# Reordered diagonal-block and row matmuls of the attention scores in PSUM, per-half semaphores everywhere, and a shifted scatter schedule

A Trainium2 kernel in raw Bass, reviewed for correctness before it was run.

## The reference

~~~python
import numpy as np
import jax
import jax.numpy as jnp
def _softmax(x, axis=-1):
    return jax.nn.softmax(x, axis=axis)
def _gelu(x):
    return jax.nn.gelu(x, approximate=True)
def _silu(x):
    return jax.nn.silu(x)
def _sigmoid(x):
    return jax.nn.sigmoid(x)
def _layernorm(x, axis=-1, eps=1e-05):
    m = jnp.mean(x, axis=axis, keepdims=True)
    v = jnp.var(x, axis=axis, keepdims=True)
    return (x - m) / jnp.sqrt(v + eps)
def _scatter_add(tgt, idx, src, axis=0):
    return tgt.at[idx].add(src)
def _segment_sum(src, seg, n):
    return jax.ops.segment_sum(src, seg, n)
kernel_name = 'mk_seq_postln_d1_jaxref_r4_88f30e'
def setup_inputs(seed: int=0):
    np.random.seed(seed)
    _w = jnp.asarray
    def _L0_attn_setup():
        import jax, jax.numpy as jnp
        import numpy as np
        import math
        DIM = 256
        NUM_HEADS = 16
        HEAD_DIM = DIM // NUM_HEADS
        MAX_BIAS = 8.0
        SCALE = HEAD_DIM ** (-0.5)
        def _alibi_slopes(n):
            def pow2(n):
                start = 2.0 ** (-2.0 ** (-(math.log2(n) - 3)))
                return [start * start ** i for i in range(n)]
            if math.log2(n).is_integer():
                return pow2(n)
            c = 2 ** math.floor(math.log2(n))
            return pow2(c) + _alibi_slopes(2 * c)[0::2][:n - c]
        def _rotate_half(t):
            t1, t2 = jnp.split(t, 2, axis=-1)
            return jnp.concatenate([-t2, t1], axis=-1)
        key = jax.random.key(seed)
        k1, k2, k3, k4 = jax.random.split(key, 4)
        B, N, C = (2, 512, DIM)
        x = jax.random.normal(k1, (B, N, C), dtype=jnp.float32)
        qkv_w = jax.random.normal(k2, (3 * C, C), dtype=jnp.float32) * C ** (-0.5)
        proj_w = jax.random.normal(k3, (C, C), dtype=jnp.float32) * C ** (-0.5)
        proj_b = jax.random.normal(k4, (C,), dtype=jnp.float32) * 0.01
        slopes = jnp.asarray(np.array(_alibi_slopes(NUM_HEADS), dtype=np.float32))
        return {'x': x, 'qkv_w': qkv_w, 'proj_w': proj_w, 'proj_b': proj_b, 'slopes': slopes}
    _L0_attn_in = _L0_attn_setup()
    def _L0_ffn_setup():
        import jax, jax.numpy as jnp
        import numpy as np
        E = 8
        K = 2
        key = jax.random.key(seed)
        ks = jax.random.split(key, 8)
        B, T, d = (4, 512, 256)
        h = 4 * d // E
        s = 0.02
        X = jax.random.normal(ks[0], (B, T, d), jnp.float32)
        routing_W = jax.random.normal(ks[1], (E, d), jnp.float32) * s
        expert_bias = jnp.zeros((E,), jnp.float32)
        sW1 = jax.random.normal(ks[2], (d, h), jnp.float32) * s
        sb1 = jnp.zeros((h,), jnp.float32)
        sW2 = jax.random.normal(ks[3], (h, d), jnp.float32) * s
        sb2 = jnp.zeros((d,), jnp.float32)
        rW1 = jax.random.normal(ks[4], (E, d, h), jnp.float32) * s
        rb1 = jnp.zeros((E, h), jnp.float32)
        rW2 = jax.random.normal(ks[5], (E, h, d), jnp.float32) * s
        rb2 = jnp.zeros((E, d), jnp.float32)
        return dict(X=X, routing_W=routing_W, expert_bias=expert_bias, sW1=sW1, sb1=sb1, sW2=sW2, sb2=sb2, rW1=rW1, rb1=rb1, rW2=rW2, rb2=rb2)
    _L0_ffn_in = _L0_ffn_setup()
    _d = {'L0_attn_x': _L0_attn_in['x'], 'L0_attn_qkv_w': _L0_attn_in['qkv_w'], 'L0_attn_proj_w': _L0_attn_in['proj_w'], 'L0_attn_proj_b': _L0_attn_in['proj_b'], 'L0_attn_slopes': _L0_attn_in['slopes'], 'L0_ffn_routing_W': _L0_ffn_in['routing_W'], 'L0_ffn_expert_bias': _L0_ffn_in['expert_bias'], 'L0_ffn_sW1': _L0_ffn_in['sW1'], 'L0_ffn_sb1': _L0_ffn_in['sb1'], 'L0_ffn_sW2': _L0_ffn_in['sW2'], 'L0_ffn_sb2': _L0_ffn_in['sb2'], 'L0_ffn_rW1': _L0_ffn_in['rW1'], 'L0_ffn_rb1': _L0_ffn_in['rb1'], 'L0_ffn_rW2': _L0_ffn_in['rW2'], 'L0_ffn_rb2': _L0_ffn_in['rb2']}
    _x0 = _d['L0_attn_x']
    _d['L0_attn_x'] = jax.random.normal(jax.random.fold_in(jax.random.key(seed), 1), (16, 512, 256), dtype=_x0.dtype)
    del _x0
    return _d
def reference(L0_attn_x, L0_attn_qkv_w, L0_attn_proj_w, L0_attn_proj_b, L0_attn_slopes, L0_ffn_routing_W, L0_ffn_expert_bias, L0_ffn_sW1, L0_ffn_sb1, L0_ffn_sW2, L0_ffn_sb2, L0_ffn_rW1, L0_ffn_rb1, L0_ffn_rW2, L0_ffn_rb2):
    def _L0_attn_ref(x, qkv_w, proj_w, proj_b, slopes):
        import jax, jax.numpy as jnp
        import numpy as np
        import math
        DIM = 256
        NUM_HEADS = 16
        HEAD_DIM = DIM // NUM_HEADS
        MAX_BIAS = 8.0
        SCALE = HEAD_DIM ** (-0.5)
        def _alibi_slopes(n):
            def pow2(n):
                start = 2.0 ** (-2.0 ** (-(math.log2(n) - 3)))
                return [start * start ** i for i in range(n)]
            if math.log2(n).is_integer():
                return pow2(n)
            c = 2 ** math.floor(math.log2(n))
            return pow2(c) + _alibi_slopes(2 * c)[0::2][:n - c]
        def _rotate_half(t):
            t1, t2 = jnp.split(t, 2, axis=-1)
            return jnp.concatenate([-t2, t1], axis=-1)
        B, N, C = x.shape
        H, D = (NUM_HEADS, HEAD_DIM)
        qkv = (x @ qkv_w.T).reshape(B, N, 3, H, D).transpose(2, 0, 3, 1, 4)
        q, k, v = (qkv[0], qkv[1], qkv[2])
        inv_freq = 1.0 / 10000.0 ** (jnp.arange(0, D, 2, dtype=jnp.float32) / D)
        freqs = jnp.arange(N, dtype=jnp.float32)[:, None] * inv_freq[None, :]
        sin = jnp.tile(jnp.sin(freqs), (1, 2))
        cos = jnp.tile(jnp.cos(freqs), (1, 2))
        q = q * cos + _rotate_half(q) * sin
        k = k * cos + _rotate_half(k) * sin
        attn = jnp.einsum('bhqd,bhkd->bhqk', q, k) * SCALE
        pos = jnp.arange(N, dtype=jnp.float32)
        diff = pos[None, :] - pos[:, None]
        diff = jnp.where(diff > 0, 0.0, diff)
        alibi = diff[None, :, :] * slopes[:, None, None] * MAX_BIAS
        attn = attn + alibi[None]
        w = jax.nn.softmax(attn, axis=-1)
        out = jnp.einsum('bhqk,bhkd->bhqd', w, v)
        out = out.transpose(0, 2, 1, 3).reshape(B, N, C)
        return out @ proj_w.T + proj_b
    def _L0_ffn_ref(X, routing_W, expert_bias, sW1, sb1, sW2, sb2, rW1, rb1, rW2, rb2):
        import jax, jax.numpy as jnp
        import numpy as np
        E = 8
        K = 2
        B, T, d = X.shape
        shared = jax.nn.silu(X @ sW1 + sb1) @ sW2 + sb2
        logits = jnp.einsum('btd,ed->bte', X, routing_W) + expert_bias
        activation = jnp.sqrt(jax.nn.softplus(logits))
        top_vals, top_idx = jax.lax.top_k(activation, K)
        combine = jnp.sum(jax.nn.one_hot(top_idx, E, dtype=X.dtype) * top_vals[..., None], axis=-2)
        Xf = X.reshape(-1, d)
        cf = combine.reshape(-1, E)
        hdn = jax.nn.silu(jnp.einsum('nd,edh->enh', Xf, rW1) + rb1[:, None, :])
        y = jnp.einsum('enh,ehd->end', hdn, rW2) + rb2[:, None, :]
        routed = jnp.einsum('ne,end->nd', cf, y).reshape(B, T, d)
        return shared + routed
    x = L0_attn_x
    x = _layernorm(x + _L0_attn_ref(x, L0_attn_qkv_w, L0_attn_proj_w, L0_attn_proj_b, L0_attn_slopes), axis=-1)
    x = _layernorm(x + _L0_ffn_ref(x, L0_ffn_routing_W, L0_ffn_expert_bias, L0_ffn_sW1, L0_ffn_sb1, L0_ffn_sW2, L0_ffn_sb2, L0_ffn_rW1, L0_ffn_rb1, L0_ffn_rW2, L0_ffn_rb2), axis=-1)
    return x
_drawn_inputs = setup_inputs
def setup_inputs(seed=0):
    import zlib
    import numpy as np
    out = dict(_drawn_inputs(seed))
    spreads = {'L0_ffn_expert_bias': (0.0, 0.1),
     'L0_ffn_sb1': (0.0, 0.732),
     'L0_ffn_sb2': (0.0, 0.1),
     'L0_ffn_rb1': (0.0, 0.501),
     'L0_ffn_rb2': (0.0, 0.1)}
    factors = {'L0_attn_proj_b': 4.119}
    for name, (base, spread) in spreads.items():
        noise = np.random.default_rng([zlib.crc32(name.encode()), seed]).standard_normal(out[name].shape)
        drawn = base * np.exp(spread * noise) if base else spread * noise
        out[name] = jnp.asarray(drawn.astype(out[name].dtype))
    for name, factor in factors.items():
        out[name] = (out[name] * factor).astype(out[name].dtype)
    return out
~~~

## The kernel before

This version passed the check below.

Parts that the change does not touch are left out, as marked.

~~~python
from contextlib import ExitStack
import numpy as np
import concourse.bass as bass
from concourse import mybir
ALU = mybir.AluOpType
ACT = mybir.ActivationFunctionType
F32 = mybir.dt.float32
BF16 = mybir.dt.bfloat16
F16 = mybir.dt.float16
F32R = mybir.dt.float32r
U32 = mybir.dt.uint32
AX = mybir.AxisListType.X
NB, T, C = 16, 512, 256
H, D = 16, 16
E = 8
NC = NB * 32
LAG = 14
APART = tuple(range(32))
PV = (1, 3)
EPS = 1e-5
NBOUND = 7
SWAP = [(i // 16) * 16 + (i % 16 + 8) % 16 for i in range(32)]
QK = ((-23, -22), (-18, -17), (-11, -7), (-5, -1))
SHUFFLE = (2, 2, 2, 5)
ROPE = (1, 1, 1, 2, 2)
PARTS_OUT = 5
V = ((11, 12), (17, 19))
XT_LOAD = -41
X_LOAD = 43
ASSEMBLE = -4
M_SPLIT, M_OUT, M_IN = (-1, -1, 2)
EVAC = 24
SUMS_OUT, SUMS_IN, RECIP, REC_OUT, REC_IN, SCALE = (1, 2, 5, 5, 6, 8)
PAIR = 9
BIASX, LAST_BIASX = 56, 48
PROJ = ((61, 61), (62, 65))
RESIDUAL = (61, 65)
VAR1 = 66
NORM1 = (68, 68)
TURN = (69, 71)
ROUTE = 72
LOGITS = 73
LOGITS_ADD = 73
TOP2 = (74, 75)
RANK = 77
PLACE = 77
TABLE = (77, 78, 79, 80, 81, 82)
SCATTER = (78, 79, 80, 81, 82, 83, 84, 84)
UP = (76, 77)
GATE = 85
DOWN = (87, 88)
BASE_OUT = 97
EXPS = 76
SOFTPLUS = (78, 99)
POW = 104
LAST_EXPS, LAST_SOFTPLUS, LAST_POW = (76, (77, 78), 79)
LOADB, TURNB, UPB, GATEB, DOWNB, STOREB = (-3, 0, 1, 2, 3, 4)
GROUPS = (6, 6, 2)
BLOCKS_AT = ((90, 4.0, 25, 252, 4.0), (92, 2.0, 27, 148, 2.0), (104, 1.25, 15, 128, 3.0))
FINALS_AT = ((278, 13, 6, 356, 13), (158, 7, 6, 214, 7), (138, 4, 2, 300, 6))
DENSE = 2
DENSE_AT = ((96, 1.75), (80, 1))
LOADD, GATED, DOWND = (-16, 1, 2)
WEIGHTS, VAR3, NORM3, OUTD = (-1, 24, 26, 27)
BASE_IN, GATHER, ADD, VAR2, NORM2, OUT = range(6)
FINAL_STEPS = ((-1, (1, 2, 2, 4), (3, 4, 5, 6), 6, 8, 9), (2, (0, 1, 3, 4), (6, 7, 8, 9), 9, 10, 11))
LATE, PREP, PADS = (14, (21, 23, 25, 27), 43)
WARM = (5, 6, 4, 4, 5)
NG = 3
NX = 4
LEAD = D - 1
FIRST, LAST = -36, NC + 200
SPARSE = NB - DENSE
ROWS = 256
REGION = ROWS + 512 * max(GROUPS)
ALL_GROUPS = GROUPS + (1,) * DENSE
GROUP_OF = [g for g, n in enumerate(ALL_GROUPS) for _ in range(n)]
LAST_OF = [sum(ALL_GROUPS[:g + 1]) - 1 for g in range(len(ALL_GROUPS))]
NBLOCKS = [4 * n + E - 1 for n in GROUPS]
FIRST_BLOCK = [sum(NBLOCKS[:g]) for g in range(len(GROUPS) + 1)]
JMAX, TMAX = max(NBLOCKS), 2 * max(GROUPS)
BLOCK_OF = {32 * LAST_OF[g] + (at + int(j * per) if j < n else at2 + int((j - n) * per2)): FIRST_BLOCK[g] + j
            for g, (at, per, n, at2, per2) in enumerate(BLOCKS_AT) for j in range(NBLOCKS[g])}
FINAL_OF = {32 * LAST_OF[g] + (at + int(k * per) if k < n else at2 + int((k - n) * per2)): LAST_OF[g] + 1 - GROUPS[g] + k
            for g, (at, per, n, at2, per2) in enumerate(FINALS_AT) for k in range(GROUPS[g])}
NGG, NGL = 3, 9
FIRST_LATE = 4 * GROUPS[0]
DENSE_OF = {32 * (SPARSE + k) + at + int(x * per): E * k + x for k, (at, per) in enumerate(DENSE_AT) for x in range(E)}
BANK = ([(("down", j), DOWN[j], DOWN[j]) for j in range(2)] + [(("qk", i), QK[i][0], QK[i][-1]) for i in range(4)]
# ... lines 90 to 93 left out
BANKB = [(("downb", 0), DOWNB), (("upb", 0), UPB), (("turnb", 0), TURNB)]
def due(s, at):
    b, r = divmod(s - at, 32)
    return b if r == 0 and 0 <= b < NB else -1
def group_due(s, at, last):
    b = due(s, at)
    if b in LAST_OF and b < SPARSE:
        return LAST_OF.index(b)
    b = due(s, last)
    return LAST_OF.index(b) if b >= SPARSE else -1
def loads(first, ahead, after):
    at = {n: s for s, n in first.items()}
    slots = {}
    for n in sorted(at):
        slots.setdefault(max([at[n] + ahead] + ([at[n - 4] + after] if n > 3 else [])), []).append(n)
    return slots
LOAD_BLOCKS, LOAD_EXPERTS = loads(BLOCK_OF, LOADB, DOWNB), loads(DENSE_OF, LOADD, DOWND)
def block_due(s, at):
    return BLOCK_OF.get(s - at, -1)
def final_due(s, step, t=0):
    for kind, steps in enumerate(FINAL_STEPS):
        at = steps[step][t] if step in (GATHER, ADD) else steps[step]
        b = FINAL_OF.get(s - at, -1)
        if b >= 0 and (b >= GROUPS[0]) == (kind == 1):
            return b
    return -1
def gathered(k):
    if k < FIRST_LATE:
        return k % NGG, k // NGG + 1
    i, n = (k - FIRST_LATE) % NGL, (k - FIRST_LATE) // NGL + 1
    return i, n + (len(range(i, FIRST_LATE, NGG)) if i < NGG else 0)
def dense_due(s, at):
    return DENSE_OF.get(s - at, -1)
def last_due(s, at):
    return next((k for k in range(DENSE) if s == 32 * (SPARSE + k) + DENSE_AT[k][0] + at), -1)
def bank_uses():
    left, uses, G = [0] * NG, [0] * NG, {}
    for s in range(FIRST, LAST):
        order = [(job, due(s, at), s + end - at) for job, at, end in BANK
                 if 0 <= due(s, at) < (SPARSE if job[0] == "rank" else NB)]
        order += [(("upd", 0), dense_due(s, 0), s)] if dense_due(s, 0) >= 0 else []
        order += [(job, block_due(s, at), s) for job, at in BANKB if block_due(s, at) >= 0]
        for job, n, end in order:
# ... lines 137 to 143 left out
def _build(nc, ctx, A, out):
    def sb(name, shape, dt=F32):
        return ctx.enter_context(nc.sbuf_tensor(name, shape, dt))
    def ps(name, shape, dt=F32):
        return ctx.enter_context(nc.psum_tensor(name, shape, dt))
    def dr(name, shape, dt):
        return nc.dram_tensor(name, shape, dt, kind="Internal").ap()
    def sem(name):
        return ctx.enter_context(nc.semaphore(name))
    qa = [sb(f"qa{i}", [128, 2, T]) for i in range(4)]
    ka = [sb(f"ka{i}", [128, 2, T]) for i in range(4)]
    ee = sb("ee", [128, 2, 7, T])
    vv = [sb(f"vv{i}", [128, LEAD + 4 * (D + 1) + 1, H]) for i in range(2)]
    xT = [sb(f"xT{i}", [128, 2, T]) for i in range(2)]
# ... lines 158 to 173 left out
    idf = sb("idf", [128, 128])
    tri = sb("tri", [128, 4, 128], BF16)
    mAB = sb("mAB", [128, 2, 8, 64], BF16)
    sl = sb("sl", [128, H])
    slb = sb("slb", [128, H], BF16)
    slp = sb("slp", [128, 7, H])
    slc = sb("slc", [128, 1])
    negm = sb("negm", [128, 2, 4, 4])
    mp = sb("mp", [128, 2, 2, 2, 2, 4])
    mT = sb("mT", [128, 2, 32])
# ... lines 184 to 289 left out
    G = bank_uses()
    SETS = 6
    GROUP_OF_BLOCK = [g for g, n in enumerate(NBLOCKS) for _ in range(n)]
# ... lines 293 to 308 left out
    def query_rows(e, g, some):
        q_ = d_part[g // 4 % 2][0, 4 * (g % 4):4 * (g % 4) + 4]
        for a in some:
# ... lines 312 to 315 left out
            r0 = 64 * a + 32
            e.dma_start(qa[g % 4][r0:r0 + 16, :, :], q_[a::2, :, 1, :].rearrange("a d t -> d a t")).then_inc(qk_in[g % 4], 16)
    block = ctx.enter_context(nc.Block())
    @block.sync
    def _(e):
# ... lines 321 to 334 left out
        def parts_out(b, i):
# ... lines 336 to 340 left out
            e.dma_start(d_part[b % 2][side].rearrange("h d p t -> (h d) p t")[128 * half_:128 * half_ + 128],
                        parts_q if 4 * b + i == 1 else parts[:, :, :]).then_inc(p_w if 4 * b + i else p_k0, 16)
        def key_rows(g):
            k_ = d_part[g // 4 % 2][1, 4 * (g % 4):4 * (g % 4) + 4]
            for c in range(2):
                r0 = 64 * c
                e.dma_start(ka[g % 4][r0:r0 + 32, :, :], k_[c::2].rearrange("a d p t -> (d p) a t")).then_inc(qk_in[g % 4], 16)
                e.dma_start(ka[g % 4][r0 + 32:r0 + 48, :, :], k_[c::2, :, 0, :].rearrange("a d t -> d a t")
                            ).then_inc(qk_in[g % 4], 16)
        def assemble(g):
            if g > 3:
                e.wait_ge(s_t, 16 * (g - 3))
            if g == 1:
                e.wait_ge(s_bias2, 4)
# ... lines 355 to 418 left out
        def load_expert(n):
            x = n % E
            if n > 3:
                e.wait_ge(s_yd, n - 3)
            else:
                e.wait_ge(rb_w, 32)
                e.wait_ge(g_full[bk("v", 1, NB - 1)], full("v", 1, NB - 1))
# ... lines 426 to 445 left out
        for s in range(FIRST, LAST):
            if (g := (s - M_OUT) // 8 - 1) >= 0 and (s - M_OUT) % 8 == 0 and g < 4 * NB:
                m_out(g)
            if (g := (s - M_IN) // 8 - 1) >= 0 and (s - M_IN) % 8 == 0 and g < 4 * NB:
                m_rows_in(g)
            for g in range(4):
# ... lines 452 to 494 left out
            for i in range(4):
                if (b := due(s, QK[i][-1] + SHUFFLE[i] + PARTS_OUT)) >= 0:
                    parts_out(b, i)
                    if 4 * b + i == 1:
                        e.wait_ge(p_k0, 16)
                        key_rows(0)
            if (g := (s - ASSEMBLE) // 8) >= 0 and (s - ASSEMBLE) % 8 == 0 and g < 4 * NB:
                assemble(g)
            if (b := due(s, XT_LOAD)) > 1:
# ... lines 504 to 507 left out
                base_out(b)
            for n in LOAD_EXPERTS.get(s, ()):
                load_expert(n)
            if (k := last_due(s, OUTD)) >= 0:
                e.wait_ge(s_od, k + 1)
                e.dma_start(out[SPARSE + k].rearrange("(t p) c -> p t c", p=128), x1[(SPARSE + k) % 2][:, :, :]
                            ).then_inc(out_d, 16)
            if (b := final_due(s, BASE_IN)) >= 0:
                base_in(b)
        for i in range(2):
            e.wait_ge(out_w[i], 16 * ((SPARSE + 1 - i) // 2))
        e.wait_ge(out_d, 16 * DENSE)
    @block.tensor
    def _(e):
        def warm(n):
            for _ in range(n):
                e.matmul(pT[:, 0, 0:C], zb[:, 0:128], zb[:, 0:C], start=True, stop=True)
        def score_wait(s):
            if s == 0:
                warm(WARM[3])
                e.wait_ge(p_w, 16)
                warm(WARM[4])
            g = s // 8
            e.wait_ge(qk_in[g % 4], group_in(g))
            if s == 0:
                e.wait_ge(l_tri, 32)
                e.wait_ge(s_slope, 4)
        def score_rows(s, k):
            if s > 0:
                e.wait_ge(s_max, 2 * (s - 1) + k + 1)
            g, i, t, hh = s // 8, (s // 4) % 2, 2 * (s % 2) + k, (s // 2) % 2
            r = slice(64 * hh, 64 * hh + 62)
            e.matmul(pS[:, k, :], qa[g % 4][r, i, t * 128:t * 128 + 128].bitcast(F32R),
                     ka[g % 4][r, i, :].bitcast(F32R), start=True, stop=False)
        def score_block(s, k, a):
            i, t, hh = (s // 4) % 8, 2 * (s % 2) + k, (s // 2) % 2
            r, c0 = slice(64 * hh, 64 * hh + 64), t * 128 + 64 * a
            last = e.matmul(pS[:, k, c0:c0 + 64], tri[r, a, :], mAB[r, 1, i, :], start=False, stop=(a == 1))
            if a == 1:
                last.then_inc(s_s, 1)
        def turned_wait(d):
            g = d // 8
            e.wait_ge(m_in[g % 2], 32 * (g // 2 + 1))
        def turned_rows(d, k):
            if d > 0:
                e.wait_ge(s_exp, 2 * (d - 1) + k + 1)
            g, kt, i, hh = d // 8, 2 * (d // 4 % 2) + k, d % 2, d // 2 % 2
            r = slice(64 * hh, 64 * hh + 64)
            e.matmul(pT[:, k, :], ka[g % 4][r, i, kt * 128:kt * 128 + 128].bitcast(F32R),
                     qa[g % 4][r, i, :].bitcast(F32R), start=True, stop=False)
        def turned_block(d, k, a):
            kt, i, hh = 2 * (d // 4 % 2) + k, 2 * (d // 8 % 4) + d % 2, d // 2 % 2
            r, c0 = slice(64 * hh, 64 * hh + 64), kt * 128 + 64 * a
            last = e.matmul(pT[:, k, c0:c0 + 64], tri[r, 2 + a, :], mAB[r, 0, i, :], start=False, stop=(a == 1))
            if a == 1:
                last.then_inc(s_t, 1)
        def beside(p, s, k):
            g, i, t, hh = s // 8, (s // 4) % 2, 2 * (s % 2) + k, (s // 2) % 2
            r = slice(64 * hh, 64 * hh + 62)
            e.matmul(p[:, k, :], qa[g % 4][r, i, t * 128:t * 128 + 128].bitcast(F32R),
                     ka[g % 4][r, i, :].bitcast(F32R), start=True, stop=True)
        def weighted_values(w, k):
            g, b = w // 2, w // 8
            if k == 0:
                e.wait_ge(s_exp, 8 * w + 8)
                e.wait_ge(g_free[bk("v", w % 2, b)], full("v", w % 2, b))
                if w % 2 == 0 and g > 0:
                    e.wait_ge(s_ev, g)
            kt = 2 * (w % 2) + k
            for hh in range(4):
                h = (g % 4) * 4 + hh
                r0, m = ((LEAD + 1, D + 1), (0, 32))[g % 2]
                last = e.matmul(pV[32 * hh:32 * hh + m, :], vv[b % 2][:, 17 * kt + r0:17 * kt + r0 + m, h],
                                ee[:, k, (4 * w + 2 * (hh % 2) + hh // 2) % 7, :], start=(kt == 0), stop=(kt == 3))
            if k == 1:
                last.then_inc(s_pv, 1)
        def bank(job, i, b):
            n = G[(job, i), b][1]
            if n:
                e.wait_ge(g_free[bk(job, i, b)], n)
            return pG[bk(job, i, b)]
        def qk(b, i, c):
            half_, side = i // 2, 1 - i % 2
            col = side * 256 + half_ * 128
            if c == 0:
                if b == 0 and i > 1:
                    warm(WARM[i - 1])
                bank("qk", i, b)
                e.wait_ge(l_xT, 16 * (b + 1))
                if b == 0 and side == 0:
                    e.wait_ge(s_qscale, half_ + 1)
                if b == 0 and side == 1:
                    e.wait_ge((l_k0, l_qkv)[half_], (16, 32)[half_])
            last = e.matmul(pG[bk("qk", i, b)][:, :], wqkv[:, c, col:col + 128], xT[b % 2][:, c, :],
# ... lines 602 to 646 left out
        def rank(b):
            p = bank("rank", 0, b)
            e.wait_ge(s_both, b + 1)
            e.matmul(p[:, 0:32], before[:, 0, :], both[:, :, :].rearrange("p t e -> p (t e)"), start=True, stop=False,
                     skip_group_check=True)
            for n in (3, 2, 1):
                e.matmul(p[:, 32 - 8 * n:32], before[:, 1, :], both[:, 0:n, :].rearrange("p t e -> p (t e)"),
                         start=False, stop=(n == 1), skip_group_check=True)
            for t in range(4):
                last = e.matmul(p[:, 32:40], before[:, 1, :], both[:, t, :], start=False, stop=(t == 3),
                                skip_group_check=True)
            last.then_inc(g_full[bk("rank", 0, b)], 1)
        def up(b, c):
# ... lines 660 to 666 left out
        def down(b, j):
# ... lines 668 to 672 left out
            for k in range(2):
                t = 2 * j + k
                e.matmul(p[:, k * C:(k + 1) * C], hs[:, t * 128:t * 128 + 128], w2[:, :], start=True, stop=False)
                last = e.matmul(p[:, k * C:(k + 1) * C], on2[:, :].bitcast(F32R), sb2[:, :].bitcast(F32R),
                                start=False, stop=True)
            last.then_inc(g_full[bk("down", j, b)], 1)
        def turn_block(q):
            p = bank("turnb", 0, q)
            e.wait_ge(xg_in[q % NX], 16 * (q // NX + 1))
            for k in range(2):
                for c in range(2):
                    c0 = c * ROWS + k * 128
                    last = e.transpose(p[:, c0:c0 + 128], xg[q % NX][:, k, c * 128:c * 128 + 128], idf[:, :])
            last.then_inc(g_full[bk("turnb", 0, q)], 1)
        def up_block(q):
# ... lines 688 to 694 left out
        def down_block(q):
            p = bank("downb", 0, q)
            e.wait_ge(s_hb, q + 1)
            for k in range(2):
                e.matmul(p[:, k * C:(k + 1) * C], zbb[q % 2][:, k * 128:k * 128 + 128], wb[q % 4][:, 256:512],
                         start=True, stop=False)
                last = e.matmul(p[:, k * C:(k + 1) * C], on2[:, :].bitcast(F32R), rb2[q % 4][:, :].bitcast(F32R),
                                start=False, stop=True)
            last.then_inc(g_full[bk("downb", 0, q)], 1)
        def up_expert(n):
            b = SPARSE + n // E
            p = bank("upd", 0, n)
            e.wait_ge(wbd_in[n % 4], 32 * (n // 4 + 1))
            if n % E == 0:
                for i in range(2):
                    e.wait_ge(g_free[bk("turn", i, b)], full("turn", i, b))
            for c in range(2):
                last = e.matmul(p[:, :], wbd[n % 4][:, c * 128:c * 128 + 128], x1T[b % 2][:, c, :],
                                start=(c == 0), stop=(c == 1))
            last.then_inc(g_full[bk("upd", 0, n)], 1)
        def down_expert(n):
            e.wait_ge(s_hd, n + 1)
            if n < 2:
                e.wait_ge((s_max, s_exp)[n], 2 * NC)
            else:
                e.wait_ge(s_acc, n - 1)
            for t in range(4):
                p = (pS, pT)[n % 2][:, t // 2, (t % 2) * C:(t % 2) * C + C]
                e.matmul(p, zbd[n % 2][:, t * 128:t * 128 + 128], wbd[n % 4][:, 256:512], start=True, stop=False)
                last = e.matmul(p, on2[:, :].bitcast(F32R), rbd[n % 4].bitcast(F32R), start=False, stop=True)
            last.then_inc(s_yd, 1)
        def pair(s):
            d = s - LAG
            if 0 <= s < NC:
                score_wait(s)
            if 0 <= d < NC:
                turned_wait(d)
            apart = s % 32 in APART
            for k in range(2):
                if 0 <= s < NC:
                    score_rows(s, k)
                if 0 <= d < NC:
                    turned_rows(d, k)
                if 0 <= s < LAG:
                    beside(pT, s ^ 2, k)
                if NC <= s < NC + LAG:
                    if s == NC:
                        e.wait_ge(s_max, 2 * NC)
                    beside(pS, (d & -4) + (0, 2)[d // 2 % 2 == 0], k)
                for kk in ((k,) if apart else (0, 1) if k == 1 else ()):
                    for a in range(2):
                        if 0 <= s < NC:
                            score_block(s, kk, a)
                        if 0 <= d < NC:
                            turned_block(d, kk, a)
        e.wait_ge(s_zb0, 1)
        warm(WARM[0])
        for s in range(FIRST, LAST):
            pair(s)
            for k in range(2):
                w, r = divmod(s - LAG - PV[k], 4)
                if r == 3 and 0 <= w < NC // 4:
                    weighted_values(w, k)
            for j in range(2):
                if (b := due(s, DOWN[j])) >= 0:
                    down(b, j)
            for i in range(4):
                for c in range(2):
                    if (b := due(s, QK[i][c])) >= 0:
                        qk(b, i, c)
            for j in range(2):
                for t in range(2):
                    if (b := due(s, V[j][t])) >= 0:
                        v(b, j, t)
            for j in range(2):
                for t in range(2):
                    if (b := due(s, PROJ[j][t])) >= 0:
                        proj(b, j, t)
            for c in range(2):
                if (b := due(s, TURN[c])) >= 0:
                    turn(b, c)
            if (b := due(s, ROUTE)) >= 0:
                route(b)
            if (b := due(s, LOGITS)) >= 0:
                logits(b)
            if 0 <= (b := due(s, RANK)) < SPARSE:
                rank(b)
            for c in range(2):
                if (b := due(s, UP[c])) >= 0:
                    up(b, c)
            if (n := dense_due(s, 0)) >= 0:
                up_expert(n)
            if (n := dense_due(s, DOWND)) >= 0:
                down_expert(n)
            if (q := block_due(s, DOWNB)) >= 0:
                down_block(q)
            if (q := block_due(s, UPB)) >= 0:
                up_block(q)
            if (q := block_due(s, TURNB)) >= 0:
                turn_block(q)
    @block.vector
    def _(e):
        links = 0
        def link(ins):
            nonlocal links
            links += 1
            ins.then_inc(s_link, 1)
        def linked():
            e.wait_ge(s_link, links)
        def row_max(s):
            g, j, t = s // 8, (s // 2) % 4, 2 * (s % 2)
            if s % 32 in APART:
                for k in range(2):
                    e.wait_ge(s_s, 2 * s + k + 1)
                    e.tensor_reduce(negm[:, g % 2, j, t + k:t + k + 1], pS[:, k, :], AX, ALU.max, negate=True).then_inc(s_max, 1)
            else:
                e.wait_ge(s_s, 2 * s + 2)
                e.tensor_reduce(negm[:, g % 2, j, t:t + 2], pS[:, :, :], AX, ALU.max, negate=True).then_inc(s_max, 2)
        def m_split(g):
            i = g % 2
            e.wait_ge(s_max, 16 * g + 16)
            n_ = negm[:, i, :, :].rearrange("p (a c) t -> p c a t", c=2)
            link(e.tensor_copy(mp[:, i, :, 0, :, :].bitcast(F32R), n_))
            linked()
            link(e.tensor_tensor(mp[:, i, :, 1, :, :].bitcast(F32R), n_, mp[:, i, :, 0, :, :], ALU.subtract))
            linked()
            if g > 1:
                e.wait_ge(m_w[i], 16 * (g // 2))
            e.transpose(mT[:, i, :], mp[:, i, :, :, :, :].rearrange("p c r a t -> p (c r a t)")).then_inc(s_mT, 1)
        def reciprocals(g):
            e.wait_ge(sum_in[g % 2], 16 * (g // 2 + 1))
            if g > 1:
                e.wait_ge(rec_w[g % 2], 16 * (g // 2))
            e.reciprocal(scr[:, g % 2, :], sc[:, g % 2, :]).then_inc(s_rec, 1)
        def scale_att(g):
            e.wait_ge(rec_in[g % 2], 64 * (g // 2 + 1))
            e.tensor_tensor(pvs[:, g % SETS, :], pvs[:, g % SETS, :], rb[:, g % 2, :], ALU.mult).then_inc(s_att, 1)
        def last_pair():
            g = 4 * NB - 2
            e.wait_ge(s_att, 4 * NB)
            e.tensor_tensor(pvs[:, g % SETS, :], pvs[:, g % SETS, :], pvs[:, (g + 1) % SETS, :], ALU.add).then_inc(s_pair, 1)
        def shuffle(b, i):
            n = 4 * b + i
            e.wait_ge(g_free[bk("qk", i, b)], full("qk", i, b))
            if n == 1:
                e.stream_shuffle(sh_q, raw_q, SWAP).then_inc(s_sh, 1)
            else:
                if n:
                    e.wait_ge(s_part, n)
# ... lines 844 to 893 left out
        def top(b, n):
            if n == 1:
                linked()
            link(e.tensor_reduce(top2[:, b, n, :], R(n), AX, ALU.max))
            linked()
            link(e.tensor_tensor(R(2), R(n), over(top2[:, b, n, :]), ALU.is_equal))
            linked()
            link(e.tensor_tensor(R(3), R(2), wkey[:, :, :], ALU.mult))
            linked()
            link(e.tensor_reduce(rm[:, n, :], R(3), AX, ALU.max))
            linked()
            if n == 0 and 0 < b <= SPARSE:
                e.wait_ge(g_full[bk("rank", 0, b - 1)], full("rank", 0, b - 1))
            link(e.tensor_tensor(one[:, n, :, :], R(3), over(rm[:, n, :]), ALU.is_equal))
            linked()
            if n == 0:
                link(e.scalar_tensor_tensor(R(1), one[:, 0, :, :], -1e30, R(0), ALU.mult, ALU.add))
            else:
                e.tensor_tensor(both[:, :, :], one[:, 0, :, :], one[:, 1, :, :], ALU.add).then_inc(s_both, 1)
        def placed(b):
            p = pG[bk("rank", 0, b)]
            first = run0 if b == 0 or GROUP_OF[b] != GROUP_OF[b - 1] else run
            e.wait_ge(g_full[bk("rank", 0, b)], full("rank", 0, b))
            before_ = first[:, :].rearrange("p (a e) -> p a e", a=1).broadcast_to([128, 4, E])
# ... lines 918 to 923 left out
            linked()
            link(e.tensor_reduce(place[:, b, :, :], ones2[:, :, :, :], AX, ALU.add))
            linked()
            if b > 1:
# ... lines 928 to 990 left out
        def exponents(g):
            N = 8 * ALL_GROUPS[g]
# ... lines 993 to 1065 left out
        def add_expert(n):
# ... lines 1067 to 1078 left out
            for t in range(4):
                x_ = x1[b % 2][:, t, :]
                last = e.scalar_tensor_tensor(x_, (pS, pT)[n % 2][:, t // 2, (t % 2) * C:(t % 2) * C + C],
                                              comb[:, 0, k, t, x:x + 1], x_, ALU.mult, ALU.add)
            last.then_inc(s_acc, 1)
# ... lines 1084 to 1099 left out
        def P(n):
            return slp[:, n, :]
        e.wait_ge(l_sl, 16)
        link(e.tensor_scalar(P(0), sl[:, :], 32.0, None, ALU.mult))
# ... lines 1104 to 1128 left out
        linked()
        link(e.tensor_reduce(slc[:, :], hot, AX, ALU.add))
        linked()
        e.tensor_scalar(bpos[0:32, 0:7, :], bpos[0:32, 0:7, :], slc[0:32, 0:1], None, ALU.mult).then_inc(s_slp, 1)
        e.tensor_scalar(bpos[0:32, 21:28, :], bpos[0:32, 21:28, :], slc[0:32, 0:1], None, ALU.mult).then_inc(s_bias, 1)
        for s in range(FIRST, LAST):
            if 0 <= s < NC:
                row_max(s)
            if (g := (s - M_SPLIT) // 8 - 1) >= 0 and (s - M_SPLIT) % 8 == 0 and g < 4 * NB:
                m_split(g)
            if (q := block_due(s, GATEB)) >= 0:
# ... lines 1140 to 1155 left out
            for part in range(len(TABLE)):
                if (b := due(s, TABLE[part])) in LAST_OF and b < SPARSE:
                    table(GROUP_OF[b], part)
            for g in range(4):
# ... lines 1160 to 1165 left out
            for i in range(4):
                if (b := due(s, QK[i][-1] + SHUFFLE[i])) >= 0:
                    if 4 * b + i != 1:
                        shuffle(b, i)
                    if b == 0 and i in (0, 2):
                        rotate(i)
                    if b == 0 and i == 0:
                        split_queries()
                        scale_queries(1)
# ... lines 1175 to 1187 left out
                combine(k)
            if (n := dense_due(s, GATED)) >= 0:
                gate_expert(n)
            if (n := dense_due(s, DOWND)) >= 0:
                add_expert(n)
            if (k := last_due(s, VAR3)) >= 0:
                variances(k, 2)
            if s == PREP[0]:
                e.wait_ge(l_w, 272)
                e.tensor_scalar(w2[:, :], w2[:, :], 0.5, None, ALU.mult).then_inc(s_w2, 1)
            if s == PREP[1]:
                link(e.tensor_scalar(bias2[0][0:E, :], bias2[0][0:E, :], 2.0, None, ALU.mult))
                e.tensor_copy(on2[:, :].bitcast(F32R), th[:, 0:128])
            if s == PREP[2]:
                linked()
                e.tensor_copy(bias2[1].bitcast(F32R), bias2[0]).then_inc(s_rb, 1)
                e.wait_ge(s_rb, 1)
                e.tensor_tensor(bias2[2].bitcast(F32R), bias2[0], bias2[1], ALU.subtract).then_inc(s_rb, 1)
    @block.scalar
    def _(e):
        def exps(d):
            w, j = d // 4, 2 * (d % 2) + d // 2 % 2
            if d > 6:
                e.wait_ge(s_pv, (d - 7) // 4 + 1)
            if d == 0:
                e.wait_ge(b_w, 64)
            h = (d // 8 % 4) * 4 + j
            if (d + LAG) % 32 in APART:
                for k in range(2):
                    e.wait_ge(s_t, 2 * d + k + 1)
                    e.activation(ee[:, k, d % 7, :], pT[:, k, :], ACT.Exp, scale=slp[:, 6, h:h + 1]).then_inc(s_exp, 1)
            else:
                e.wait_ge(s_t, 2 * d + 2)
                e.activation(ee[:, :, d % 7, :], pT[:, :, :], ACT.Exp, scale=slp[:, 6, h:h + 1]).then_inc(s_exp, 2)
        def evacuate(g):
            e.wait_ge(s_pv, 2 * g + 2)
            if g >= SETS:
                e.wait_ge(g_full[bk("proj", 1, (g - SETS) // 4)], full("proj", 1, (g - SETS) // 4))
            e.copy(pvs[:, g % SETS, :], pV[:, :]).then_inc(s_ev, 1)
        def qk(b, i):
            e.wait_ge(g_full[bk("qk", i, b)], full("qk", i, b))
            n = 4 * b + i
            if n > 1:
                e.wait_ge(s_part, n - 1 if n == 2 else n)
            e.copy(raw_q if n == 1 else raw[:, :], pG[bk("qk", i, b)][:, :]).then_inc(g_free[bk("qk", i, b)], 1)
        def v(b, j):
            e.wait_ge(g_full[bk("v", j, b)], full("v", j, b))
            if b == 0:
                e.wait_ge(s_set, 1)
            if b > 1:
                e.wait_ge(s_pv, 8 * (b - 1))
            r0 = LEAD + 34 * j
            e.copy(vv[b % 2][:, r0:r0 + 34, :].rearrange("p (k d) h -> p k h d", k=2)[:, :, :, 1:17],
                   pG[bk("v", j, b)][:, :].rearrange("p (k h d) -> p k h d", k=2, h=H)).then_inc(g_free[bk("v", j, b)], 1)
        def turn(b, c):
            e.wait_ge(g_full[bk("turn", c, b)], full("turn", c, b))
            if b > 1:
                e.wait_ge(g_full[bk("up", 0, b - 2)], full("up", 0, b - 2))
            e.copy(x1T[b % 2][:, c, :], pG[bk("turn", c, b)][:, :]).then_inc(g_free[bk("turn", c, b)], 1)
        def route(b):
            e.wait_ge(g_full[bk("route", 0, b)], full("route", 0, b))
            e.copy(lgT[:, :], pG[bk("route", 0, b)][:, 0:128]).then_inc(g_free[bk("route", 0, b)], 1)
        def norm1(b, j):
# ... lines 1251 to 1254 left out
            for t in range(2 * j, 2 * j + 2):
                last = e.activation(x1[b % 2][:, t, :], z[:, t, :], ACT.Identity, bias=off[:, 0, t:t + 1],
                                    scale=rs[:, 0, t:t + 1])
            if j == 1:
                last.then_inc(s_x1, 1)
        def norm2(b):
            e.wait_ge(s_pow[1], b + 1)
            for t in range(4):
                last = e.activation(bs[b % 2][:, t, :], bs[b % 2][:, t, :], ACT.Identity, bias=off[:, 1, t:t + 1],
                                    scale=rs[:, 1, t:t + 1])
            last.then_inc(s_o, 1)
        def up(b):
# ... lines 1267 to 1270 left out
            e.wait_ge(g_free[bk("up", 0, b)], full("up", 0, b))
            e.activation(th[:, :], zb[:, :], ACT.Tanh, scale=0.5).then_inc(s_th, 1)
        def norm3(k):
            e.wait_ge(s_pow[2], k + 1)
            x_ = x1[(SPARSE + k) % 2]
            for t in range(4):
                last = e.activation(x_[:, t, :], x_[:, t, :], ACT.Identity, bias=off[:, 2, t:t + 1], scale=rs[:, 2, t:t + 1])
            last.then_inc(s_od, 1)
        def up_expert(n):
            e.wait_ge(g_full[bk("upd", 0, n)], full("upd", 0, n))
            if n > 1:
                e.wait_ge(s_yd, n - 1)
            else:
                e.wait_ge(g_full[bk("qk", 3, NB - 1)], full("qk", 3, NB - 1))
                e.wait_ge(g_full[bk("v", 1, NB - 1)], full("v", 1, NB - 1))
# ... lines 1286 to 1288 left out
            e.wait_ge(g_free[bk("upd", 0, n)], full("upd", 0, n))
            e.activation(thd[n % 2], zbd[n % 2], ACT.Tanh, scale=0.5).then_inc(s_thd, 1)
        def turn_block(q):
            e.wait_ge(g_full[bk("turnb", 0, q)], full("turnb", 0, q))
# ... lines 1293 to 1296 left out
        def up_block(q):
# ... lines 1298 to 1302 left out
            e.wait_ge(g_free[bk("upb", 0, q)], full("upb", 0, q))
            e.activation(thb[q % 2][:, :], zbb[q % 2][:, :], ACT.Tanh, scale=0.5).then_inc(s_thb, 1)
        def down_block(q):
            e.wait_ge(g_full[bk("downb", 0, q)], full("downb", 0, q))
# ... lines 1307 to 1319 left out
        e.dma_start(bpos[32:128], A["k_pos"][32:128]).then_inc(l_pos2, 16)
        e.dma_start(tri[:, :, :], A["k_tri"]).then_inc(l_tri, 16)
        e.dma_start(msk, A["k_msk"]).then_inc(l_tri, 16)
        for s in range(FIRST, LAST):
            if 0 <= s - LAG < NC:
                exps(s - LAG)
            if (q := block_due(s, STOREB)) >= 0:
                store_block(q)
# ... lines 1328 to 1330 left out
            for i in range(4):
                if (b := due(s, QK[i][-1])) >= 0:
                    qk(b, i)
                    if 4 * b + i == 1:
                        e.wait_ge(s_slp, 1)
                        e.wait_ge(l_pos2, 16)
                        for r in (slice(32, 64), slice(64, 128)):
                            for r0 in (0, 21):
                                e.activation(bpos[r, r0:r0 + 7, :], bpos[r, r0:r0 + 7, :], ACT.Copy, scale=slc[r, 0:1]
                                             ).then_inc(s_bias2, 1)
                    if 4 * b + i == 2:
# ... lines 1342 to 1358 left out
            if (g := group_due(s, EXPS, LAST_EXPS)) >= 0:
                e.wait_ge(s_lg, g + 1)
                e.activation(sp[:, 2, 0:8 * ALL_GROUPS[g]], sp[:, 1, 0:8 * ALL_GROUPS[g]], ACT.Exp).then_inc(s_u, 1)
            if (b := final_due(s, NORM2)) >= 0:
                norm2(b)
# ... lines 1364 to 1379 left out
    def _(e):
# ... lines 1381 to 1418 left out
        def gather(b, t):
# ... lines 1420 to 1426 left out
            elif k >= FIRST_LATE:
# ... lines 1428 to 1431 left out
                else:
                    e.wait_ge(s_t, 16 * (4 * NB - 3))
            elif k > 2:
                e.wait_ge(s_add, k - 2)
# ... lines 1436 to 1453 left out
        for half_ in range(2):
            r = slice(64 * half_, 64 * half_ + 64)
            c_ = slp[r, 2, :].rearrange("p (i c a) -> p c i a", c=2, a=1)[:, half_].broadcast_to([64, 8, 64])
            for k in range(2):
                m_ = msk[r, k, :].rearrange("p (a j) -> p a j", a=1).broadcast_to([64, 8, 64])
                e.tensor_tensor(mAB[r, k, :, :], m_, c_, ALU.mult).then_inc(s_slope, 1)
                e.wait_ge(s_slope, 2 * half_ + k + 1)
        for s in range(FIRST, LAST):
# ... lines 1462 to 1489 left out
def tables():
# ... lines 1491 to 1506 left out
    t["k_tri"] = np.tile(tri, (2, 1, 1)).astype(bf)
    t["k_msk"] = -np.tile(np.stack([below, k[None, :] <= k[:, None]], 1), (2, 1, 1)).astype(f)
# ... lines 1509 to 1513 left out
    t["k_pos"] = np.tile(pos, (16, 1, 1)).astype(f)
# ... lines 1515 to 1523 left out
def kernel(**inputs):
# ... lines 1525 to 1546 left out
    for n, v in a.items():
        v = np.ascontiguousarray(v)
        arrays["in_" + n] = v
        aps[n] = nc.dram_tensor("in_" + n, v.shape, mybir.dt.from_np(v.dtype), kind="ExternalInput").ap()
    out = nc.dram_tensor("out_0", (NB, T, C), F32, kind="ExternalOutput").ap()
# ... lines 1552 to 1555 left out
~~~

## The change

For the first half (k = 0) of each score pair, the small bf16 diagonal-block matmuls now go ahead of the wide float32r row matmul, while the second half keeps rows first. The two row matmuls of a slot are thereby issued back to back between the two sets of blocks. The written-bits of PSUM let the row matmul add onto the block columns and overwrite the rest, and each half signals its reader from its own last matmul. The `APART` choice, which already covered every slot, is removed, and three of the scatters are issued one slot earlier.

~~~diff
--- before.py
+++ after.py
@@ -14,9 +14,8 @@
 H, D = 16, 16
 E = 8
 NC = NB * 32
 LAG = 14
-APART = tuple(range(32))
 PV = (1, 3)
 EPS = 1e-5
 NBOUND = 7
 SWAP = [(i // 16) * 16 + (i % 16 + 8) % 16 for i in range(32)]
@@ -44,9 +43,9 @@
 TOP2 = (74, 75)
 RANK = 77
 PLACE = 77
 TABLE = (77, 78, 79, 80, 81, 82)
-SCATTER = (78, 79, 80, 81, 82, 83, 84, 84)
+SCATTER = (78, 78, 79, 80, 82, 83, 84, 84)
 UP = (76, 77)
 GATE = 85
 DOWN = (87, 88)
 BASE_OUT = 97
@@ -531,36 +530,44 @@
             e.wait_ge(qk_in[g % 4], group_in(g))
             if s == 0:
                 e.wait_ge(l_tri, 32)
                 e.wait_ge(s_slope, 4)
-        def score_rows(s, k):
+        def score_free(s, k):
             if s > 0:
                 e.wait_ge(s_max, 2 * (s - 1) + k + 1)
+        def score_rows(s, k):
             g, i, t, hh = s // 8, (s // 4) % 2, 2 * (s % 2) + k, (s // 2) % 2
             r = slice(64 * hh, 64 * hh + 62)
-            e.matmul(pS[:, k, :], qa[g % 4][r, i, t * 128:t * 128 + 128].bitcast(F32R),
-                     ka[g % 4][r, i, :].bitcast(F32R), start=True, stop=False)
+            last = e.matmul(pS[:, k, :], qa[g % 4][r, i, t * 128:t * 128 + 128].bitcast(F32R),
+                            ka[g % 4][r, i, :].bitcast(F32R), start=(k == 1), stop=(k == 0), skip_group_check=True)
+            if k == 0:
+                last.then_inc(s_s, 1)
         def score_block(s, k, a):
             i, t, hh = (s // 4) % 8, 2 * (s % 2) + k, (s // 2) % 2
             r, c0 = slice(64 * hh, 64 * hh + 64), t * 128 + 64 * a
-            last = e.matmul(pS[:, k, c0:c0 + 64], tri[r, a, :], mAB[r, 1, i, :], start=False, stop=(a == 1))
-            if a == 1:
+            last = e.matmul(pS[:, k, c0:c0 + 64], tri[r, a, :], mAB[r, 1, i, :], start=(k == 0 and a == 0),
+                            stop=(k == 1 and a == 1), skip_group_check=True)
+            if k == 1 and a == 1:
                 last.then_inc(s_s, 1)
         def turned_wait(d):
             g = d // 8
             e.wait_ge(m_in[g % 2], 32 * (g // 2 + 1))
-        def turned_rows(d, k):
+        def turned_free(d, k):
             if d > 0:
                 e.wait_ge(s_exp, 2 * (d - 1) + k + 1)
+        def turned_rows(d, k):
             g, kt, i, hh = d // 8, 2 * (d // 4 % 2) + k, d % 2, d // 2 % 2
             r = slice(64 * hh, 64 * hh + 64)
-            e.matmul(pT[:, k, :], ka[g % 4][r, i, kt * 128:kt * 128 + 128].bitcast(F32R),
-                     qa[g % 4][r, i, :].bitcast(F32R), start=True, stop=False)
+            last = e.matmul(pT[:, k, :], ka[g % 4][r, i, kt * 128:kt * 128 + 128].bitcast(F32R),
+                            qa[g % 4][r, i, :].bitcast(F32R), start=(k == 1), stop=(k == 0), skip_group_check=True)
+            if k == 0:
+                last.then_inc(s_t, 1)
         def turned_block(d, k, a):
             kt, i, hh = 2 * (d // 4 % 2) + k, 2 * (d // 8 % 4) + d % 2, d // 2 % 2
             r, c0 = slice(64 * hh, 64 * hh + 64), kt * 128 + 64 * a
-            last = e.matmul(pT[:, k, c0:c0 + 64], tri[r, 2 + a, :], mAB[r, 0, i, :], start=False, stop=(a == 1))
-            if a == 1:
+            last = e.matmul(pT[:, k, c0:c0 + 64], tri[r, 2 + a, :], mAB[r, 0, i, :], start=(k == 0 and a == 0),
+                            stop=(k == 1 and a == 1), skip_group_check=True)
+            if k == 1 and a == 1:
                 last.then_inc(s_t, 1)
         def beside(p, s, k):
             g, i, t, hh = s // 8, (s // 4) % 2, 2 * (s % 2) + k, (s // 2) % 2
             r = slice(64 * hh, 64 * hh + 62)
@@ -728,26 +735,32 @@
             if 0 <= s < NC:
                 score_wait(s)
             if 0 <= d < NC:
                 turned_wait(d)
-            apart = s % 32 in APART
+            def blocks(k):
+                for a in range(2):
+                    if 0 <= s < NC:
+                        score_block(s, k, a)
+                    if 0 <= d < NC:
+                        turned_block(d, k, a)
             for k in range(2):
                 if 0 <= s < NC:
-                    score_rows(s, k)
+                    score_free(s, k)
                 if 0 <= d < NC:
-                    turned_rows(d, k)
+                    turned_free(d, k)
+                if k == 0:
+                    blocks(0)
                 if 0 <= s < LAG:
                     beside(pT, s ^ 2, k)
                 if NC <= s < NC + LAG:
                     if s == NC:
                         e.wait_ge(s_max, 2 * NC)
                     beside(pS, (d & -4) + (0, 2)[d // 2 % 2 == 0], k)
-                for kk in ((k,) if apart else (0, 1) if k == 1 else ()):
-                    for a in range(2):
-                        if 0 <= s < NC:
-                            score_block(s, kk, a)
-                        if 0 <= d < NC:
-                            turned_block(d, kk, a)
+                if 0 <= s < NC:
+                    score_rows(s, k)
+                if 0 <= d < NC:
+                    turned_rows(d, k)
+            blocks(1)
         e.wait_ge(s_zb0, 1)
         warm(WARM[0])
         for s in range(FIRST, LAST):
             pair(s)
@@ -802,15 +815,11 @@
         def linked():
             e.wait_ge(s_link, links)
         def row_max(s):
             g, j, t = s // 8, (s // 2) % 4, 2 * (s % 2)
-            if s % 32 in APART:
-                for k in range(2):
-                    e.wait_ge(s_s, 2 * s + k + 1)
-                    e.tensor_reduce(negm[:, g % 2, j, t + k:t + k + 1], pS[:, k, :], AX, ALU.max, negate=True).then_inc(s_max, 1)
-            else:
-                e.wait_ge(s_s, 2 * s + 2)
-                e.tensor_reduce(negm[:, g % 2, j, t:t + 2], pS[:, :, :], AX, ALU.max, negate=True).then_inc(s_max, 2)
+            for k in range(2):
+                e.wait_ge(s_s, 2 * s + k + 1)
+                e.tensor_reduce(negm[:, g % 2, j, t + k:t + k + 1], pS[:, k, :], AX, ALU.max, negate=True).then_inc(s_max, 1)
         def m_split(g):
             i = g % 2
             e.wait_ge(s_max, 16 * g + 16)
             n_ = negm[:, i, :, :].rearrange("p (a c) t -> p c a t", c=2)
@@ -1211,15 +1220,11 @@
                 e.wait_ge(s_pv, (d - 7) // 4 + 1)
             if d == 0:
                 e.wait_ge(b_w, 64)
             h = (d // 8 % 4) * 4 + j
-            if (d + LAG) % 32 in APART:
-                for k in range(2):
-                    e.wait_ge(s_t, 2 * d + k + 1)
-                    e.activation(ee[:, k, d % 7, :], pT[:, k, :], ACT.Exp, scale=slp[:, 6, h:h + 1]).then_inc(s_exp, 1)
-            else:
-                e.wait_ge(s_t, 2 * d + 2)
-                e.activation(ee[:, :, d % 7, :], pT[:, :, :], ACT.Exp, scale=slp[:, 6, h:h + 1]).then_inc(s_exp, 2)
+            for k in range(2):
+                e.wait_ge(s_t, 2 * d + k + 1)
+                e.activation(ee[:, k, d % 7, :], pT[:, k, :], ACT.Exp, scale=slp[:, 6, h:h + 1]).then_inc(s_exp, 1)
         def evacuate(g):
             e.wait_ge(s_pv, 2 * g + 2)
             if g >= SETS:
                 e.wait_ge(g_full[bk("proj", 1, (g - SETS) // 4)], full("proj", 1, (g - SETS) // 4))
~~~

## The check

The check is the build for the chip, then a run in the instruction-level simulator with its race detector on. The run must end, and the outputs must be finite and agree with the reference within bounds. The ways it can end:

A. it passes
B. a data race: two accesses to the same memory (SBUF, PSUM or DRAM) that nothing orders, a PSUM bank conflict among them
C. a semaphore race: a wait that different increments can meet, or an increment or clear that is not ordered with a wait and can change what the wait sees
D. deadlock or hang: instructions wait on each other for ever, whether the build finds the cycle, the simulator stops, or the run times out
E. NaN or inf turns up in an output or on the way
F. wrong values: finite, but they differ from the reference by more than the check allows
G. a read of memory that was never written or still holds another tile's data, or an access out of bounds
H. the build refuses the kernel: no space, an operand or instruction that the hardware rules do not allow, or a check of the builder such as low-precision accumulation
I. the chip stops the program with an error

## The review, before the run

**PSUM accumulation, k = 0 (highest risk).** `score_block(s, 0, 0)` has `start=True` on 64 columns, and block a = 1 has `start=False` on the next 64. `score_rows(s, 0)` then has `start=False` on all 512 columns. By the Trainium skill's "PSUM — Partial Sum Buffer", a starting matmul clears the bits of its whole 2 KiB bank over the quadrants it writes. Later matmuls then add or overwrite element by element.
- Each `pS[:, k, :]` is 512 fp32, exactly one bank, and M = 128 touches all four quadrants.
- Block 1 therefore overwrites. The row matmul adds on 128 columns and overwrites the other 384, so no stale sums and no NaN survive from first use.
- The passing version already depends on this in `rank`: `p[:, 0:32]` starts, then `p[:, 32:40]` begins with `start=False` in a reused bank. What `rank` lacks is one matmul spanning both set and clear columns, and that is the least trusted point.

**k = 1.** Rows start, both blocks accumulate, and the last one stops. This is the old order.

**Turned side.** `turned_block` and `turned_rows` have the same shape on `pT`, and the same argument holds.

**Other writers between start and stop.** `beside(pT, …)` runs only for s < 14, when d < 0 and no turned group exists. `beside(pS, …)` runs only for s ≥ NC, when no score group exists, and it follows `e.wait_ge(s_max, 2 * NC)`. No `start` falls inside an open group of the same bank.

**Group check.** All reordered matmuls carry `skip_group_check=True`, as `rank` does. There too, a stop on a sub-range ends a wider start. A float32r matmul accumulating after a 16-bit path also has precedent in the bias matmuls of `down_block`.

**Reuse against readers.** `score_free(s, k)` waits for `2 * (s - 1) + k + 1` on `s_max`, and it now precedes the first write of that bank: `blocks(0)` for k = 0, `score_rows(s, 1)` for k = 1. `turned_free` does the same with `s_exp`. The banks for k = 0 and k = 1 are distinct, so reading one while writing the other is legal.

**Counts.** `s_s` gets +1 from `score_rows(s, 0)` and +1 from `score_block(s, 1, 1)`, each the last write of its half. After pair s it stands at 2s+2. At s = 5, the values 11 and 12 match the waits `2 * s + k + 1`. `s_t` is alike. `assemble` waits for `16 * (g - 3)`, still reached only after the last matmul that reads that group. PE completes matmuls in order, so the last increment covers the earlier blocks. `s_max` and `s_exp` still rise by two per pair.

**Deadlock.** `score_rows(s, 0)` now follows the `s_exp` wait of `turned_free(d, 0)`. The old `s_s` increment at 2s+1 came from a block that also followed that wait. Each increment has the same prior waits as before, so no new cycle appears.

**Inputs.** `score_wait` covers `l_tri`, `s_slope` and `qk_in` before the blocks at s = 0. `turned_wait` covers `m_in` before either turned matmul.

**Removed branch.** `APART` was `range(32)`, so the dropped branches in `row_max` and `exps` were dead. All shown uses are removed.

**Numerics.** Each diagonal column gets one row product and one block product. Swapping two fp32 addends gives the same sum.

**Scatter.** The order of the eight stays monotonic (78, 78, 79, 80, 82, 83, 84, 84). The first already ran at 78, after `PLACE = 77`, and two in one slot already occurred at 84. The body is not shown, so a wait that differs per piece cannot be excluded, but `placed` writes `place[:, b, :, :]` in one reduction.

Least trust: the 512-column `start=False` row matmul over mixed bits, then the unseen scatter body.

A 91%, B 2%, C 1%, D 2%, E 1%, F 2%, G 0%, H 1%, I 0%

Forecast: A.

## The result

The version passed the check. It also gave the right result on a Trainium2 chip.

## Why

The risk sits in the k = 0 banks, where the order of writes is turned round. In the new order the first write of `pS[:, 0, :]` in a pair is `score_block(s, 0, 0)`, with `start=(k == 0 and a == 0)`. By the Trainium skill's "PSUM — Partial Sum Buffer", that start clears the written-bits of the whole 2 KiB bank on every quadrant it writes. The output has 128 partitions, so all four quadrants are cleared, although only 64 columns are written.

The second block then finds its columns clear and overwrites them. The row matmul, with `start=(k == 1)` and so no start for k = 0, adds on those 128 columns and overwrites the other 384. Nothing of the pair before survives. A row matmul of 512 fp32 columns fills one bank, and it already ran as one matmul before the change, so k = 0 and k = 1 are separate banks.

Small slips would break this:
- Leaving `start=True` on the k = 0 row matmul would overwrite both blocks.
- A start on block a = 1 would clear the bits of block 0, and the row matmul would replace that block instead of adding to it.
- No start at all would add onto the scores of the pair before.

By the skill page such slips raise no error on the chip and show up as wrong numbers. None of these variants was run.

The second risk is the signal. The last k = 0 write is now the row matmul, and the increment moved there: `if k == 0: last.then_inc(s_s, 1)`. The block's increment is limited to `if k == 1 and a == 1`. Each pair still gives two increments, and `row_max` waits for `2 * s + k + 1`. Had the block kept its old `if a == 1` increment, the reader could have begun while the row matmul was still to write the bank, and the counts would have run ahead. Not run.

The third risk is reuse. The wait on `s_max` was taken out of `score_rows` into `score_free`, and `pair` calls `score_free(s, 0)` before `blocks(0)`. Left inside `score_rows`, it would come after the first write of the bank, and the blocks could land while VectorE still reduced the scores of pair s−1. Not run. `turned_free` does the same for `pT` against `exps`, through `s_exp`.

`beside` starts and stops groups of its own in the same tensors, but never inside an open group. On `pT` it runs for s < 14, when d is negative and no turned group exists. On `pS` it runs from s = NC, after `e.wait_ge(s_max, 2 * NC)`, when no score group exists.

No new wait cycle arises. In the old order the k = 0 block that raised `s_s` also came after the `s_max` and `s_exp` waits of that half, so the increments depend on the same earlier work.

Dropping `APART` changes nothing, since it held all 32 residues and the other branches were dead.

Three scatters moved one slot earlier, to slots 78, 79 and 80, with the order kept. The body of the scatter is not printed. The passing run shows that its waits suffice with these slots, but not which line provides that. The run does not separate the two edits, says nothing of speed, and does not show whether the simulator needs every `skip_group_check=True`.

## On a chip

The simulator's pass rests on its model of the written-bits; whether silicon adds and overwrites the same way inside one matmul is left open by it, and here the chip run gave the right result. The Trainium skill's "PSUM — Partial Sum Buffer" describes that behaviour as measured on trn2, element by element, with no error raised when the bits are wrong. No speed was shown.

## The review in hindsight

The forecast was right. The deciding step was to follow the bits through the k = 0 bank: "The row matmul adds on 128 columns and overwrites the other 384, so no stale sums and no NaN survive from first use." Together with the moved waits in `score_free` and `turned_free` and the increment on the last write, that closed the matmul part of the change; the scatter part stayed open.

The review was careful to say that `rank` is only a partial precedent, since no matmul there spans set and clear columns. One support is weaker than it reads: "A float32r matmul accumulating after a 16-bit path also has precedent in the bias matmuls of `down_block`." The dtypes of `zbb` and `wb` are not in the printed lines, so the precedent was assumed. The conclusion leans little on it: the version before already mixed bf16 blocks and a float32r row matmul in one bank, though in the other order, and by the skill page the written-bits decide whether a matmul adds or overwrites.

The doubt over the scatter was stated as a doubt and given little weight, which the result bears out.

## What to carry to other kernels

When the matmuls of one PSUM group are reordered, move three things together: the start flag to the new first write, the completion increment to the new last write, and the wait for the reader before the new first write. A start on a narrow slice clears the bits of its whole bank on the quadrants it writes, so on trn2 a matmul without start over more columns of that same bank and those same quadrants may follow and both add and overwrite; a later start in that bank and those quadrants, by this group or another, overwrites its own columns and makes the next matmul without start overwrite what stood in the others. On the chip a wrong flag can give wrong numbers with no error, so work the bits out column by column and quadrant by quadrant.
